# A change to a kernel

A Trainium2 kernel in raw Bass. Each change is traced through the code before it is run; then its result is given, and at the end why.

## The inputs

The reference program's inputs, by name, type and shape:

~~~text
x: float32 [3125, 256]
src: int32 [53125]
dst: int32 [53125]
edge_attr_128: float32 [53125, 128]
edge_weight: float32 [53125]
L0_gnn_Wn: float32 [256, 256]
L0_gnn_bn: float32 [256]
L0_gnn_We: float32 [256, 128]
L0_gnn_be: float32 [256]
L0_gnn_attn: float32 [1, 1, 256]
L0_ffn_Wg: float32 [256, 8]
L0_ffn_bg: float32 [8]
L0_ffn_W1: float32 [8, 256, 512]
L0_ffn_b1: float32 [8, 512]
L0_ffn_W2: float32 [8, 512, 256]
L0_ffn_b2: float32 [8, 256]
L1_gnn_W: float32 [256, 256]
L1_gnn_bias: float32 [256]
L1_gnn_gamma: float32 [256]
L1_gnn_beta: float32 [256]
L1_ffn_W_gat: float32 [256, 16]
L1_ffn_att_src: float32 [4, 4]
L1_ffn_att_dst: float32 [4, 4]
L1_ffn_b_gat: float32 [16]
L1_ffn_ln_gamma: float32 [16]
L1_ffn_ln_beta: float32 [16]
L1_ffn_W1: float32 [4, 256, 512]
L1_ffn_b1: float32 [4, 512]
L1_ffn_W2: float32 [4, 512, 256]
L1_ffn_b2: float32 [4, 256]
L1_ffn_edge_index: int32 [2, 32768]
~~~

## The kernel

This version passes the check below. Parts that the changes do not touch are left out, as marked.

~~~python
import itertools
import math
from contextlib import ExitStack
import concourse.bass as bass
import concourse.mybir as mybir
import numpy as np
F32, BF16, I32, U32 = mybir.dt.float32, mybir.dt.bfloat16, mybir.dt.int32, mybir.dt.uint32
ALU = mybir.AluOpType
ACT = mybir.ActivationFunctionType
AX = mybir.AxisListType
P = 128
N = 3125
# ... lines 13 to 21 left out
BG = 6
NCP = NC + BG
RING = 4
KB = -(-NC // BG) + 1
# ... lines 26 to 39 left out
GRING = 16
AHEAD = 6
SELF = 1 << 14
EBLOCKS = NC // BG + 1 + NT
ES = EBLOCKS * BG
# ... lines 45 to 50 left out
def emit_layernorm_project(nc, S, tag, w, n_out, keep_xT, sink, table=None, table_sb=None, before=None):
# ... lines 52 to 55 left out
    with ExitStack() as ctx:
        sb = lambda n, s, d: ctx.enter_context(nc.sbuf_tensor(tag + n, s, d))
# ... lines 58 to 66 left out
        def _(v):
            if before is not None:
                before(v)
            v.sem_inc(sunk, U)
            with v.Fori(0, OUT) as o:
# ... lines 72 to 90 left out
        def _(act):
            nc.scalar.preload_act_table(ACT.Sqrt)
            act.sem_inc(xt_ready, U)
            with act.Fori(0, OUT) as o:
# ... lines 95 to 97 left out
                for i in range(U):
                    act.wait_ge(transposed, (o + 1) * U + i + 1)
                    ins = nc.scalar.copy(xT[:, i, :], tp[:, i % SLOTS, 0:D])
                    if keep_xT:
                        ins = nc.scalar.copy(S.xnT[:, :, bass.ds(o * (U * P) + i * P, P)],
# ... lines 103 to 105 left out
        def _(pe):
            for each in (transposed, projected):
                pe.sem_inc(each, U)
            with pe.Fori(0, OUT) as o:
# ... lines 110 to 126 left out
        if table is not None:
            @block.sync
            def _(sp):
                rows = table.rearrange("(t p) d -> p t d", p=P)
                width = table.shape[1]
                with sp.Fori(0, OUT) as o:
# ... lines 133 to 136 left out
def emit_setup(nc, S, A):
# ... lines 138 to 141 left out
    with ExitStack() as ctx:
        sb = lambda n, s, d: ctx.enter_context(nc.sbuf_tensor("su_" + n, s, d))
# ... lines 144 to 148 left out
        be = sb("be", [P, KD], F32)
        dsti = sb("dsti", [P, NCP], I32)
        tilei = sb("tilei", [P, NCP], I32)
# ... lines 152 to 159 left out
        spj = sb("spj", [P, NC], I32)
# ... lines 161 to 188 left out
        def _(v):
# ... lines 190 to 235 left out
            nc.vector.tensor_scalar(starts[:], S.iota[:, 0:KB], float(BG), None, ALU.mult)
            nc.vector.tensor_scalar(cnt[:, 1:2], ends[:, 1:2], -1.0, float(NC), ALU.mult, ALU.add)
            v.drain()
            nc.vector.tensor_scalar(cnt[:, 1:2], cnt[:, 1:2], float(NC - BG), None, ALU.min)
# ... lines 240 to 272 left out
def emit_edge_scores(nc, S, A, scatter, rec, rec_dram):
# ... lines 274 to 277 left out
    with ExitStack() as ctx:
        sb = lambda n, s, d: ctx.enter_context(nc.sbuf_tensor("es_" + n, s, d))
# ... lines 280 to 286 left out
        posi, lanei = sb("posi", [P, NC], I32), sb("lanei", [P, NC], I32)
# ... lines 288 to 296 left out
        GB = BG * P
# ... lines 298 to 300 left out
        def _(sp):
            sp.wait_ge(filled, 1)
            sp.dma_start(rec_dram.rearrange("(p c) r -> p c r", p=P), S.erec_sb[:]).then_inc(emptied, 16)
            with sp.Fori(0, NPIECE // 2) as o:
# ... lines 305 to 313 left out
        def _(pool):
# ... lines 315 to 317 left out
            issued = itertools.count()
# ... lines 319 to 325 left out
        def _(v):
# ... lines 327 to 336 left out
            v.sem_inc(read, 2)
            v.sem_inc(tile_read, 1)
# ... lines 339 to 372 left out
            with v.Fori(0, NPIECE // 2) as o:
# ... lines 374 to 377 left out
                    rank_tile(o * 3 + i)
                    if i == 1:
                        rank_tile(o * 3 + 2)
                    v.wait_ge(mm, 2 * o + i + 1)
                    c = o * (2 * PIECE) + i * PIECE
                    nc.vector.tensor_tensor(
                        picked[:].rearrange("p (a c) t -> p a (c t)", a=2), ps[i][:, 0:2, 0:HALF * NT],
                        S.src_tile[:, bass.ds(c, PIECE), :].rearrange("p (a c) t -> p a (c t)", a=2), ALU.mult)
                    v.drain()
                    nc.vector.tensor_reduce(S.score[:, bass.ds(c, PIECE)], picked[:], AX.X, ALU.add)
                    v.drain()
                    nc.vector.tensor_tensor(S.score[:, bass.ds(c, PIECE)], S.score[:, bass.ds(c, PIECE)],
                                            ps[i][:, 2, 0:PIECE], ALU.add)
                    v.drain().then_inc(read, 1)
            with v.Fori(NT - 1, NT) as t:
                rank_tile(t)
            v.drain()
            nc.vector.tensor_copy(S.eranges[:], row[:])
            nc.vector.tensor_copy(posi[:], pos[:])
            v.drain()
            nc.vector.tensor_scalar(lanei[:], posi[:], P - 1, None, ALU.bitwise_and)
            v.drain()
            nc.vector.tensor_scalar(posi[:], posi[:], 7, None, ALU.logical_shift_right)
            nc.vector.tensor_copy(part[:], lanei[:])
            v.drain()
            nc.vector.tensor_copy(pos[:], posi[:])
            v.drain()
            nc.vector.scalar_tensor_tensor(part[:], part[:], float(ES), pos[:], ALU.mult, ALU.add)
            v.drain()
            nc.vector.tensor_copy(rec[:, 1:NC + 1, 0], part[:])
            nc.vector.memset(S.score[:, NC:NCP], 0.0)
            nc.vector.tensor_scalar(S.score[:, 0:NC], S.score[:, 0:NC], S.bias_attn[:, 0:1], None, ALU.add)
            v.drain()
            nc.vector.tensor_scalar(picked[:, 0:17, :].rearrange("p c t -> p (c t)")[:, 0:NC], S.score[:, 0:NC], 0.01, None, ALU.mult)
            v.drain()
            nc.vector.tensor_tensor(S.score[:, 0:NC], S.score[:, 0:NC],
                                    picked[:, 0:17, :].rearrange("p c t -> p (c t)")[:, 0:NC], ALU.max)
            v.drain()
        @block.tensor
        def _(pe):
            def rank_tile(t):
                pe.wait_ge(tile_read, t + 1)
                counts = tile_hot[:, bass.ds(t, 1), :].rearrange("p a c -> p (a c)")
                nc.tensor.matmul(psr[:, 0:NC], trib[:], counts, start=True, stop=True)
                nc.tensor.matmul(pst[:, 0:NC], onesb[:], counts, start=True, stop=True).then_inc(ranked, 1)
            pe.wait_ge(split, 1)
            pe.wait_ge(hots, 1)
            with pe.Fori(0, NPIECE // 2) as o:
                for i in range(2):
                    rank_tile(o * 3 + i)
                    pe.wait_ge(read, 2 * o + i + 1)
                    pe.wait_ge(arrived[i], 32 * o + 32)
                    for c in range(PIECE):
                        nc.tensor.matmul(ps[i][:, 2, c:c + 1], ea[:, i, c * P:(c + 1) * P], S.we_attn[:, 0:1],
                                         start=True, stop=True).then_inc(step, 1)
                    if i == 1:
                        rank_tile(o * 3 + 2)
                    pe.wait_ge(hot, 2 * o + i + 1)
                    for c in range(PIECE):
                        for k in range(3):
                            ins = nc.tensor.matmul(ps[i][:, c // HALF, (c % HALF) * NT:(c % HALF + 1) * NT],
                                                   onehot[:, i, c * P:(c + 1) * P], parts[:, k, :],
                                                   start=(k == 0), stop=(k == 2))
                        ins.then_inc(step if c < PIECE - 1 else mm, 1)
            with pe.Fori(NT - 1, NT) as t:
                rank_tile(t)
def tile_range(nc, eng, S, t):
    word = eng.value_load(S.ranges[0:1, bass.ds(t, 1)], min_val=2 * PACK, max_val=NT * KB * PACK)
    return eng.snap(word // PACK), eng.snap(word % PACK)
def chunk_of(nc, eng, g, g0, c0):
    return eng.snap(nc.s_assert_within(c0 + (g - g0) * BG, 0, NC, skip_runtime_bounds_check_because=
                                       "a tile's blocks end within a block of its last chunk"))
def slot_of(nc, eng, g, blocks, size):
    return eng.snap(nc.s_assert_within(g * size, 0, (blocks - 1) * size, skip_runtime_bounds_check_because=
                                       "whole blocks of all tiles are at most so many"))
def emit_aggregate(nc, S, tag, table, softmax):
    sem = S.sem
    gathered = [sem(f"{tag}_g{i}") for i in range(BG)]
    indexed, agg_done, masked, weighed = sem(tag + "_idx"), sem(tag + "_agg"), sem(tag + "_msk"), sem(tag + "_w")
    best, best_t, negs, negs_w, closed, evac = (sem(f"{tag}_{n}") for n in ("best", "bestT", "negs", "negsW", "closed", "evac"))
# ... lines 458 to 464 stand in the diff
        ne = sb("ne", [P, BG, P], F32)
        mb = sb("mb", [P, BG, P], F32)
        top = sb("top", [P, BG // 2, P], F32)
        top1 = sb("top1", [P, P], F32)
        m = sb("m", [P, 1], F32)
        diag = sb("diag", [P, P], F32)
        negm = sb("negm", [P, P], F32)
        rden = sb("rden", [P, 1], F32)
        relu = sb("relu", [P, D], F32)
        ps = ctx.enter_context(nc.psum_tensor(tag + "ps", [P, 2 * 512], F32))
        psT = ctx.enter_context(nc.psum_tensor(tag + "psT", [P, 512], F32))
        psM = ctx.enter_context(nc.psum_tensor(tag + "psM", [P, 512], F32))
        block = ctx.enter_context(nc.Block())
        source = S.src if softmax else S.esource
        class Tiles:
            def __init__(self, eng, who):
                self.eng = eng
                self.start, self.stop, self.first = (eng.alloc_register(f"{tag}_{who}_{n}") for n in ("start", "stop", "first"))
                eng.reg_mov(self.stop, 0)
            def load(self, t):
                if softmax:
                    self.next, self.next_first = tile_range(nc, self.eng, S, t)
                else:
                    self.next = self.eng.value_load(S.eranges[0:1, bass.ds(t + 1, 1)], min_val=0, max_val=EBLOCKS)
            def step(self):
                self.eng.reg_mov(self.start, self.stop)
                self.eng.reg_mov(self.stop, self.next)
                if softmax:
                    self.eng.reg_mov(self.first, self.next_first)
                    self.block, self.at = self.eng.snap(self.start), self.eng.snap(self.first)
            def blocks(self):
                return self.eng.Fori(self.start, self.stop)
            def first_block(self):
                return self.eng.Fori(self.block, self.block + 1)
            def other_blocks(self):
                return self.eng.Fori(self.block + 1, self.stop)
            def chunk(self, g):
                if softmax:
# ... lines 503 to 529 stand in the diff
            def find_max(t):
                pe.wait_ge(best, t + 1)
                nc.tensor.transpose(psT[:, 0:P], top1[:], S.ident[:]).then_inc(best_t, 1)
            def spread_max(t):
                pe.wait_ge(negs, t + 1)
                nc.tensor.matmul(psM[:, 0:P], S.ones[:, 0:P], diag[:], start=True, stop=True).then_inc(negs_w, 1)
            def open_tile(t):
                tiles.load(t)
                tiles.step()
                pe.wait_ge(evac, t + 1)
                nc.tensor.matmul(sum_of(t), S.zeros[0:1, 0:P], S.iota[0:1, 0:width], start=True, stop=False)
            def add_blocks(t, blocks):
                with blocks as g:
                    for i in range(BG):
                        pe.wait_ge(gathered[i], g * 16 + 16)
                        pe.wait_ge(weighed, (g + RING - 1) * BG + i + 2)
                        nc.tensor.matmul(sum_of(t), w[:, i, :], rows[:, i, 0:width],
                                         start=False, stop=False).then_inc(agg_done, 1)
            def close_tile(t):
                nc.tensor.matmul(sum_of(t), S.zeros[0:1, 0:P], S.iota[0:1, 0:width],
                                 start=False, stop=True).then_inc(closed, 1)
            if softmax:
                find_max(0)
                spread_max(0)
                with pe.Fori(0, NT - 1) as t:
                    find_max(t + 1)
                    open_tile(t)
                    add_blocks(t, tiles.first_block())
                    spread_max(t + 1)
                    add_blocks(t, tiles.other_blocks())
                    close_tile(t)
                open_tile(NT - 1)
                add_blocks(NT - 1, tiles.blocks())
                close_tile(NT - 1)
            else:
                with pe.Fori(0, NT) as t:
                    open_tile(t)
                    add_blocks(t, tiles.blocks())
                    close_tile(t)
        if not softmax:
            @block.vector
            def _(v):
                v.sem_inc(weighed, (RING - 1) * BG + 1)
                v.sem_inc(evac, 2)
                tiles = Tiles(v, "v")
                with v.Fori(0, NT) as t:
                    tiles.load(t)
                    tiles.step()
# ... lines 578 to 584 stand in the diff
                    nc.vector.tensor_tensor(S.agg[:, bass.ds(t * D, D)], ps[:, bass.ds(t % 2 * 512, D)], S.bias_row[:], ALU.add
                                            ).then_inc(evac, 1)
            @block.scalar
            def _(act):
# ... lines 589 to 594 stand in the diff
            v.sem_inc(evac, 2)
            ahead, middle, tiles = Tiles(v, "scan"), Tiles(v, "mid"), Tiles(v, "v")
            def pass_on():
                tiles.next, tiles.next_first = middle.stop, middle.first
                tiles.step()
                middle.next, middle.next_first = ahead.stop, ahead.first
                middle.step()
            def mask(to, t, c, i):
                nc.vector.tensor_scalar(to[:, i, :], S.iota[:, bass.ds(t * P, P)], S.dstf[:, bass.ds(c + i, 1)], -BIG,
                                        ALU.not_equal, ALU.mult)
            def scan(t):
                ahead.load(t)
                ahead.step()
                nc.vector.memset(top[:], -BIG)
                v.drain()
                with ahead.blocks() as g:
                    c = ahead.chunk(g)
                    for i in range(BG):
                        mask(mb, t, c, i)
                    v.drain()
                    for i in range(BG):
                        if i == BG // 2:
                            v.drain()
                        nc.vector.scalar_tensor_tensor(top[:, i % (BG // 2), :], mb[:, i, :], S.score[:, bass.ds(c + i, 1)],
                                                       top[:, i % (BG // 2), :], ALU.add, ALU.max)
                    v.drain()
                nc.vector.tensor_reduce(top1[:], top[:].rearrange("p i n -> p n i"), AX.X, ALU.max).then_inc(best, 1)
            def negate_max(t):
                v.wait_ge(best_t, t + 1)
                nc.vector.tensor_reduce(m[:], psT[:, 0:P], AX.X, ALU.max)
                v.drain()
                nc.vector.tensor_scalar(m[:], m[:], -0.1 * BIG, -1.0, ALU.max, ALU.mult)
                v.drain()
                nc.vector.tensor_scalar(diag[:], S.ident[:], m[:, 0:1], None, ALU.mult).then_inc(negs, 1)
            def keep_max(t):
                v.wait_ge(negs_w, t + 1)
                nc.vector.tensor_copy(negm[:], psM[:, 0:P])
                v.drain()
            def mask_blocks(t, blocks):
                with blocks as g:
                    c = tiles.chunk(g)
                    nc.vector.tensor_tensor(ne[:], S.iota[:, bass.ds(t * P, P)].unsqueeze(1).to_broadcast([P, BG, P]),
                                            S.dstf[:, bass.ds(c, BG)].unsqueeze(2).to_broadcast([P, BG, P]), ALU.not_equal)
                    v.drain()
                    v.wait_ge(weighed, g * BG + 1)
                    nc.vector.scalar_tensor_tensor(nb[:, bass.ds(g % RING, 1), :, :].rearrange("p a i n -> p (a i) n"), ne[:], -BIG,
                                                   negm[:].unsqueeze(1).to_broadcast([P, BG, P]), ALU.mult, ALU.add
                                                   ).then_inc(masked, 1)
                    v.drain()
            def finish_tile(t, n):
                at = t % 2 * 512
                v.wait_ge(closed, n)
                nc.vector.tensor_scalar(rden[:], ps[:, bass.ds(at + D, 1)], 1e-16, None, ALU.add)
                v.drain()
                nc.vector.reciprocal(rden[:], rden[:])
                v.drain()
                nc.vector.tensor_scalar(relu[:], ps[:, bass.ds(at, D)], rden[:, 0:1], 0.0, ALU.mult, ALU.max).then_inc(evac, 1)
                v.drain()
                nc.vector.tensor_tensor(S.x[:, bass.ds(t * D, D)], S.x[:, bass.ds(t * D, D)], relu[:], ALU.add)
            scan(0)
            negate_max(0)
            middle.next, middle.next_first = ahead.stop, ahead.first
            middle.step()
            scan(1)
            pass_on()
            keep_max(0)
            mask_blocks(0, tiles.first_block())
            negate_max(1)
            mask_blocks(0, tiles.other_blocks())
            scan(2)
            with v.Fori(1, NT - 2) as t:
                pass_on()
                keep_max(t)
                mask_blocks(t, tiles.first_block())
                negate_max(t + 1)
                mask_blocks(t, tiles.other_blocks())
                finish_tile(t - 1, t)
                scan(t + 2)
            pass_on()
            keep_max(NT - 2)
            mask_blocks(NT - 2, tiles.first_block())
            negate_max(NT - 1)
            mask_blocks(NT - 2, tiles.other_blocks())
            finish_tile(NT - 3, NT - 2)
            pass_on()
            keep_max(NT - 1)
            mask_blocks(NT - 1, tiles.blocks())
            finish_tile(NT - 2, NT - 1)
            finish_tile(NT - 1, NT)
            v.drain()
        @block.scalar
        def _(act):
            nc.scalar.preload_act_table(ACT.Exp)
            act.sem_inc(weighed, (RING - 1) * BG + 1)
            tiles = Tiles(act, "act")
            with act.Fori(0, NT) as t:
                tiles.load(t)
                tiles.step()
                with tiles.blocks() as g:
                    c = tiles.chunk(g)
# ... lines 695 to 702 stand in the diff
        return
    if k < 2 * KH:
        pool.wait_ge(up_done, group * 2 * KH + k + 1)
    else:
        pool.wait_ge(down_done, U + group * U + k - 2 * KH + 1)
def emit_experts(nc, S, tag, A, n_experts, gate, beside=()):
    sem = S.sem
    PER = 2 * KH
    HALVES = ((0, 3), (3, U))
    W1, b1, W2, b2 = A[tag + "_W1"], A[tag + "_b1"], A[tag + "_W2"], A[tag + "_b2"]
    arrived1, arrived2, small, live1, live2 = (sem(f"{tag}_{n}") for n in ("w1", "w2", "small", "live1", "live2"))
    up_done, hid_ready, down_done, added = (sem(f"{tag}_{n}") for n in ("up", "hid", "down", "add"))
    with ExitStack() as ctx:
        sb = lambda n, s, d: ctx.enter_context(nc.sbuf_tensor(tag + n, s, d))
        w1, next1 = sb("w1", [P, KD, H0], F32), sb("w1n", [P, KD, H0], F32)
        w2, next2 = sb("w2", [P, KH, D], F32), sb("w2n", [P, KH, D], F32)
        bias1, bias_now = sb("b1", [P, n_experts, KH], F32), sb("b1now", [P, KH], F32)
        hid = [sb(f"hid{i}", [P, KH, (b - a) * P], F32) for i, (a, b) in enumerate(HALVES)]
        b2_rows = sb("b2", [P, n_experts, D], F32)
        up = [ctx.enter_context(nc.psum_tensor(f"{tag}up{i}", [P, 512], F32)) for i in range(2)]
        down = [ctx.enter_context(nc.psum_tensor(f"{tag}dn{i}", [P, 512], F32)) for i in range(U)]
        block = ctx.enter_context(nc.Block())
        def add_tiles(v, e, g):
            x_of = lambda j: S.x[:, bass.ds(g * (U * D) + j * D, D)]
            gate_of = lambda j: gate[:, bass.ds(g * U + j, 1), bass.ds(e, 1)].rearrange("p a b -> p (a b)")
            for j in range(U):
                nc.vector.scalar_tensor_tensor(x_of(j), b2_rows[:, bass.ds(e, 1), :].rearrange("p a d -> p (a d)"), gate_of(j),
                                               x_of(j), ALU.mult, ALU.add)
            v.drain()
            for j in range(U):
                v.wait_ge(down_done, U + (e * OUT + g) * U + j + 1)
                nc.vector.scalar_tensor_tensor(x_of(j), down[j][:, 0:D], gate_of(j), x_of(j), ALU.mult, ALU.add).then_inc(added, 1)
            v.drain()
        @block.sync
        def _(sp):
            def load(e):
                sp.dma_start(next1[:], W1[bass.ds(e, 1), :, :].rearrange("a (k p) h -> p (a k) h", p=P)).then_inc(arrived1, 16)
            def load2(e):
                sp.dma_start(next2[:], W2[bass.ds(e, 1), :, :].rearrange("a (k p) d -> p (a k) d", p=P)).then_inc(arrived2, 16)
            load(0)
            load2(0)
            with nc.allow_non_contiguous_dma(reason="biases, one element to a partition"):
                sp.dma_start(bias1[:], b1.rearrange("e (k p) -> p e k", p=P)).then_inc(small, 16)
            sp.dma_start(b2_rows[:], b2.unsqueeze(0).to_broadcast([P, n_experts, D])).then_inc(small, 16)
            with sp.Fori(1, n_experts) as e:
                sp.wait_ge(live1, e)
                load(e)
                sp.wait_ge(live2, e)
                load2(e)
            for scatter in beside:
                scatter.finish(sp)
        if beside:
            @block.gpsimd
            def _(pool):
                total = sum(scatter.last - scatter.first for scatter in beside)
                issued = itertools.count()
                def pace(pool):
                    wait_for_event(pool, next(issued) * n_experts * OUT * (PER + U) // total, up_done, down_done)
                for scatter in beside:
                    scatter.run(pool, pace)
        @block.tensor
        def _(pe):
            pe.sem_inc(down_done, U)
            with nc.Fori(0, n_experts, engines=[pe.engine], head_slot={pe.engine: 0}) as e:
                with pe.Fori(0, OUT) as g:
                    turn = e * OUT + g
                    pe.wait_ge(live1, e + 1)
                    for half, (a, b) in enumerate(HALVES):
                        size = (b - a) * P
                        for m in range(KH):
                            q = half * KH + m
                            pe.wait_ge(hid_ready, turn * PER + q + 1)
                            for k in range(KD):
                                ins = nc.tensor.matmul(up[q % 2][:, 0:size], w1[:, k, m * P:(m + 1) * P],
                                                       S.xnT[:, k, bass.ds(g * (U * P) + a * P, size)],
                                                       start=(k == 0), stop=(k == KD - 1))
                            ins.then_inc(up_done, 1)
                    pe.wait_ge(live2, e + 1)
                    for half, (a, b) in enumerate(HALVES):
                        pe.wait_ge(hid_ready, turn * PER + (half + 1) * KH + 2)
                        for j in range(a, b):
                            pe.wait_ge(added, turn * U + j + 1)
                            for k in range(KH):
                                ins = nc.tensor.matmul(down[j][:, 0:D], hid[half][:, k, (j - a) * P:(j - a + 1) * P],
# ... lines 787 to 789 left out
        def _(act):
            nc.scalar.preload_act_table(ACT.Gelu)
            act.sem_inc(hid_ready, 2)
            act.wait_ge(small, 32)
            with act.Fori(0, n_experts) as e:
                act.wait_ge(down_done, U + e * NT)
                act.wait_ge(arrived2, e * 16 + 16)
                nc.scalar.copy(w2[:], next2[:]).then_inc(live2, 1)
                nc.scalar.copy(bias_now[:].unsqueeze(1), bias1[:, bass.ds(e, 1), :])
                act.drain()
                with act.Fori(0, OUT) as g:
                    turn = e * OUT + g
                    for half, (a, b) in enumerate(HALVES):
                        act.wait_ge(down_done, turn * U + b)
                        for m in range(KH):
                            q = half * KH + m
                            act.wait_ge(up_done, turn * PER + q + 1)
                            nc.scalar.activation(hid[half][:, m, :], up[q % 2][:, 0:(b - a) * P], ACT.Gelu,
                                                 bias=bias_now[:, m:m + 1]).then_inc(hid_ready, 1)
        @block.vector
        def _(v):
# ... lines 811 to 814 left out
            v.sem_inc(added, U)
# ... lines 816 to 818 left out
            with v.Fori(0, n_experts - 1) as e:
                with v.Fori(0, OUT - 1) as g:
                    add_tiles(v, e, g)
                weights_over(e + 1)
                with v.Fori(OUT - 1, OUT) as g:
                    add_tiles(v, e, g)
            with v.Fori(n_experts - 1, n_experts) as e:
                with v.Fori(0, OUT) as g:
# ... lines 827 to 844 left out
        sb = lambda n, s, d: ctx.enter_context(nc.sbuf_tensor("t2" + n, s, d))
# ... lines 846 to 859 left out
        sb = lambda n, s, d: ctx.enter_context(nc.sbuf_tensor("bn" + n, s, d))
# ... lines 861 to 909 left out
class Scatter:
# ... lines 911 to 915 left out
    def run(self, pool, pace):
        R = self.rec.shape[2]
        for c in range(self.first, self.last):
# ... lines 919 to 922 left out
            pool.indirect_dma_start(self.rec_dram, bass.IndirectOffsetOnAxis(ap=self.rec[:, c + 1, 0:1], axis=0),
# ... lines 924 to 931 left out
def emit_sort_edges(nc, S, A):
# ... lines 933 to 939 left out
    with ExitStack() as ctx:
        sb = lambda n, s, d: ctx.enter_context(nc.sbuf_tensor("so_" + n, s, d))
        srci, dsti, part_i = (sb(n, [P, GC], I32) for n in ("src", "dst", "parti"))
# ... lines 943 to 945 left out
        before = sb("before", [P, NT, GC + 1], F32)
# ... lines 947 to 1115 left out
        def _(act):
            nc.scalar.preload_act_table(ACT.Relu)
            for b in range(GC // B1):
                act.wait_ge(counted, b + 1)
                nc.scalar.copy(before[:, :, 1 + b * B1:1 + (b + 1) * B1],
# ... lines 1121 to 1127 left out
def emit_gate_and_experts(nc, S, A, out):
    sem = S.sem
    gathered = [sem(f"gt_g{i}") for i in range(GRING)]
# ... lines 1131 to 1136 left out
    J, H = GJ, HEADS
# ... lines 1138 to 1140 left out
    with ExitStack() as ctx:
        sb = lambda n, s, d: ctx.enter_context(nc.sbuf_tensor("gt_" + n, s, d))
        source, flag = sb("source", [P, J], I32), sb("flag", [P, J], I32)
# ... lines 1144 to 1182 left out
        def _(sp):
# ... lines 1184 to 1192 left out
            with sp.Fori(1, NE1) as e:
# ... lines 1194 to 1211 left out
        def _(pool):
            pool.wait_ge(unpacked, 1)
            for j in range(J):
                turn, lane = divmod(j, GRING)
                if turn:
                    pool.wait_ge(gathered[lane], 16 * turn)
                wait_for_event(pool, j * NE1 * OUT * (PER + U) // J, up_done, down_done)
                pool.indirect_dma_start(land[:, j, :], None, S.table_gat,
                                        bass.IndirectOffsetOnAxis(ap=source[:, j:j + 1], axis=0)).then_inc(gathered[lane], 16)
            pool.wait_ge(saved, 16)
            for t in range(NT):
# ... lines 1223 to 1225 left out
                pool.indirect_dma_start(sums[:, t, :], None, S.gstate,
                                        bass.IndirectOffsetOnAxis(ap=S.gend[:, t:t + 1], axis=0)).then_inc(drawn[lane], 16)
        @block.vector
        def _(v):
# ... lines 1230 to 1241 left out
            nc.vector.tensor_scalar(source[:], S.rec_sb[:, :, 0], SELF - 1, None, ALU.bitwise_and)
# ... lines 1243 to 1253 left out
            v.sem_inc(taken, U)
# ... lines 1255 to 1257 left out
            with v.Fori(0, NE1 - 1) as e:
                with v.Fori(0, OUT - 1) as g:
                    take_tiles(e, g)
                weights_over(e + 1)
                with v.Fori(OUT - 1, OUT) as g:
# ... lines 1263 to 1276 left out
            for i in range(GRING):
                v.wait_ge(gathered[i], 16 * ((J - i + GRING - 1) // GRING))
# ... lines 1279 to 1382 left out
            for g in range(OUT):
# ... lines 1384 to 1389 left out
                v.sem_inc(tiled, 1)
        @block.scalar
        def _(act):
            nc.scalar.preload_act_table(ACT.Gelu)
            act.sem_inc(hid_ready, 2)
            act.wait_ge(small, 32)
            with act.Fori(0, NE1) as e:
                act.wait_ge(down_done, U + e * NT)
                act.wait_ge(arrived2, e * 16 + 16)
                nc.scalar.copy(w2, next2).then_inc(live2, 1)
                nc.scalar.copy(bias_now[:].unsqueeze(1), bias1[:, bass.ds(e, 1), :])
                act.drain()
                with act.Fori(0, OUT) as g:
                    turn = e * OUT + g
                    for half, (a, b) in enumerate(HALVES):
                        act.wait_ge(down_done, turn * U + b)
                        for m in range(KH):
                            q = half * KH + m
                            act.wait_ge(up_done, turn * PER + q + 1)
                            nc.scalar.activation(hid[half][:, m, :], up[q % 2][:, 0:(b - a) * P], ACT.Gelu,
# ... lines 1410 to 1419 left out
        def _(pe):
            pe.sem_inc(down_done, U)
            with nc.Fori(0, NE1, engines=[pe.engine], head_slot={pe.engine: 0}) as e:
                with pe.Fori(0, OUT) as g:
                    turn = e * OUT + g
                    pe.wait_ge(live1, e + 1)
                    for half, (a, b) in enumerate(HALVES):
                        size = (b - a) * P
                        for m in range(KH):
                            q = half * KH + m
# ... lines 1430 to 1436 left out
                    for half, (a, b) in enumerate(HALVES):
                        pe.wait_ge(hid_ready, turn * PER + (half + 1) * KH + 2)
                        for j in range(a, b):
                            pe.wait_ge(taken, turn * U + j + 1)
                            for k in range(KH):
                                ins = nc.tensor.matmul(down[j][:, 0:D], hid[half][:, k, (j - a) * P:(j - a + 1) * P],
# ... lines 1443 to 1452 left out
def build_kernel(nc, A, out):
    with ExitStack() as ctx:
# ... lines 1455 to 1464 left out
        def sb(n, s, d, c=ctx):
            return c.enter_context(nc.sbuf_tensor("k_" + n, s, d))
# ... lines 1467 to 1473 left out
        S.gend = sb("gend", [P, NT], I32)
        S.rec_sb = sb("rec", [P, GJ, 1], I32)
# ... lines 1476 to 1479 left out
        S.src = sb_edges("src", [P, NCP], I32)
        S.dstf, S.ew, S.score, S.srct = (sb_edges(n, [P, NCP], F32) for n in ("dstf", "ew", "score", "srct"))
        S.ranges = sb_edges("ranges", [P, NT], I32)
        S.erec_sb = sb_edges("erec", [P, ES, 3], I32)
        S.esource, S.elane, S.eweight = (sb_edges(n, [P, ES], d) for n, d in (("esource", I32), ("elane", F32), ("eweight", F32)))
        S.eranges = sb_edges("eranges", [P, NT + 1], I32)
        S.lane_row = dram("lane_row", [NC * P], BF16)
        recg = sb_edges("recg", [P, GREC + 1, 2], I32)
        S.recg = recg
        rec_dram = dram("records", [P * GREC, 1], I32)
        S.glane_row, S.gtile_row = dram("glane_row", [GE], BF16), dram("gtile_row", [GE], BF16)
        S.gstate = dram("gstate", [GSLOTS, GROW], F32)
        rece = sb_edges("rece", [P, NC + 1, 4], I32)
        erec_dram = dram("erecords", [P * ES, 3], I32)
# ... lines 1494 to 1636 left out
~~~

## The check

Each version is built for the chip and then run in the instruction-level simulator with its race detector on. The run must end, and the outputs must be finite and agree with the reference within bounds. A version can fail by a data race, a semaphore race, a deadlock, NaN or inf, wrong values, a read of memory that it has not written, or a refusal by the build. The simulator fills memory that was never written with NaN and refuses most reads of bytes that still belong to an earlier tile.

## Change 1, to the kernel above

~~~diff
--- before.py
+++ after.py
@@ -458,7 +458,7 @@
     width = D + 1 if softmax else D
     with ExitStack() as ctx:
         sb = lambda n, s, d: ctx.enter_context(nc.sbuf_tensor(tag + n, s, d))
-        idx = sb("idx", [P, BG], I32)
+        idx = sb("idx", [P, 2 * BG], I32)
         rows = sb("rows", [P, BG, TW], F32)
         w = sb("w", [P, BG, P], F32)
         nb = sb("nb", [P, RING, BG, P], F32)
@@ -503,27 +503,39 @@
                     return chunk_of(nc, self.eng, g, self.block, self.at)
                 return slot_of(nc, self.eng, g, EBLOCKS, BG)
         def put_indices(act, g, c):
-            for i in range(BG):
-                act.wait_ge(agg_done, g * BG + i + 1)
-                nc.scalar.copy(idx[:, i:i + 1], source[:, bass.ds(c + i, 1)]).then_inc(indexed, 1)
+            act.wait_ge(agg_done, g * BG + 1)
+            nc.scalar.copy(idx[:, bass.ds(g % 2 * BG, BG)], source[:, bass.ds(c, BG)]).then_inc(indexed, 1)
         @block.gpsimd
         def _(pool):
             if softmax:
                 total = tile_range(nc, pool, S, NT - 1)[0]
             else:
                 total = pool.value_load(S.eranges[0:1, NT:NT + 1], min_val=1, max_val=EBLOCKS)
-            count = pool.alloc_register(tag + "_count")
-            pool.reg_mov(count, 0)
-            with pool.Fori(0, total) as g:
+            pairs = pool.snap((pool.snap(total) + 1) // 2)
+            count, block_count = pool.alloc_register(tag + "_count"), pool.alloc_register(tag + "_blocks")
+            pool.reg_mov(count, 1)
+            pool.reg_mov(block_count, 0)
+            def gather_block(half):
+                pool.reg_add(block_count, block_count, 1)
+                pool.wait_ge(indexed, 1)
+                pool.wait_ge(indexed, block_count)
                 for i in range(BG):
                     pool.reg_add(count, count, 1)
-                    pool.wait_ge(indexed, 1)
-                    pool.wait_ge(indexed, count)
+                    pool.wait_ge(agg_done, 1)
+                    pool.wait_ge(agg_done, count)
                     pool.indirect_dma_start(rows[:, i, 0:TW], None, table,
-                                            bass.IndirectOffsetOnAxis(ap=idx[:, i:i + 1], axis=0)).then_inc(gathered[i], 16)
+                                            bass.IndirectOffsetOnAxis(ap=idx[:, half * BG + i:half * BG + i + 1], axis=0)
+                                            ).then_inc(gathered[i], 16)
+            with pool.Fori(0, pairs):
+                for half in range(2):
+                    gather_block(half)
+            landed = pool.snap(pairs * 32)
+            for i in range(BG):
+                pool.wait_ge(gathered[i], 16)
+                pool.wait_ge(gathered[i], landed)
         @block.tensor
         def _(pe):
-            pe.sem_inc(agg_done, BG)
+            pe.sem_inc(agg_done, BG + 1)
             tiles = Tiles(pe, "pe")
             def sum_of(t):
                 return ps[:, bass.ds(t % 2 * 512, width)]
@@ -578,7 +590,7 @@
                     with tiles.blocks() as g:
                         c = tiles.chunk(g)
                         for i in range(BG):
-                            v.wait_ge(agg_done, g * BG + i + 1)
+                            v.wait_ge(agg_done, g * BG + i + 2)
                             nc.vector.tensor_scalar(w[:, i, :], S.iota[:, 0:P], S.elane[:, bass.ds(c + i, 1)],
                                                     S.eweight[:, bass.ds(c + i, 1)], ALU.is_equal, ALU.mult).then_inc(weighed, 1)
                     v.wait_ge(closed, t + 1)
@@ -589,6 +601,7 @@
                 total = act.value_load(S.eranges[0:1, NT:NT + 1], min_val=1, max_val=EBLOCKS)
                 with act.Fori(0, total) as g:
                     put_indices(act, g, slot_of(nc, act, g, EBLOCKS, BG))
+                act.drain().then_inc(indexed, 1)
             return
         @block.vector
         def _(v):
@@ -695,8 +708,9 @@
                     put_indices(act, g, c)
                     act.wait_ge(masked, g + 1)
                     for i in range(BG):
-                        act.wait_ge(agg_done, g * BG + i + 1)
+                        act.wait_ge(agg_done, g * BG + i + 2)
                         nc.scalar.activation(w[:, i, :], nb[:, bass.ds(g % RING, 1), i, :].rearrange("p a n -> p (a n)"), ACT.Exp, bias=S.score[:, bass.ds(c + i, 1)]).then_inc(weighed, 1)
+            act.drain().then_inc(indexed, 1)
 def wait_for_event(pool, event, up_done, down_done):
     group, k = divmod(event - AHEAD, 2 * KH + U)
     if group < 0:
~~~

### Trace

1. Hunks in order.
- `idx` goes from `[P, BG]` to `[P, 2 * BG]` I32, 24 bytes more per partition.
- `put_indices` becomes one wait on `agg_done` and one six-column scalar copy into half `g % 2`, with one `indexed` increment per block.
- The pool loop runs over `pairs`, two blocks a trip. It counts blocks for `indexed` and columns for `agg_done`, gathers from `idx[:, half * BG + i]`, and waits on every `gathered[i]` at the end.
- The PE seed of `agg_done` goes from 6 to 7.
- The vector waits for `w` (edge case) and the scalar waits for `w` (softmax case) go from `+ 1` to `+ 2`.
- `act.drain().then_inc(indexed, 1)` is added after the scalar loop in both cases.

2. Value of `agg_done`. The seed is 7 and each matmul adds 1, so matmul (g, i) brings it to 7 + 6g + i + 1. A wait for matmul (g-1, i) therefore needs 7 + 6g - 6 + i + 1 = 6g + i + 2. The two shifted waits, `g * BG + i + 2`, are exactly that. For g=0 the values run 2..7 and the seed meets them all. For g=1, i=0 the wait is 8, reached by matmul (0,0). So `w[:, i, :]` is rewritten only after its reader has finished.

3. Does the pool protect `rows`? The index copy no longer waits per column, so the pool must. `count` starts at 1 and `reg_add` precedes the wait, so block g column i waits for 1 + 6g + i + 1 = 6g + i + 2.
- Block 0 waits for 2..7, met by the seed.
- Block 1 waits for 8..13, which are matmuls (0,0)..(0,5).
- Block 10, column 3 waits for 65. Matmul (9,3) gives 7 + 54 + 3 + 1 = 65.

The gather into `rows[:, i, 0:TW]` follows the matmul that read the column. That matmul waited for `gathered[i]` at `g * 16 + 16`. Hence at most one DMA per `gathered[i]` is in flight, and no partial counts of two DMAs mix. The Trainium skill's DMA page warns about that sharing; it does not occur here.

4. Does the index copy overwrite indices still being read? Block g writes half g%2, last read by the gathers of block g-2. The wait is `g * BG + 1`. Subtracting the seed leaves 6g - 6 matmuls, which are all of blocks 0..g-2.
- g=0 waits for 1 and g=1 waits for 7, both met by the seed.
- g=2 waits for 13, reached by matmul (0,5), the last of block 0.

MATMULs complete in program order by the skill's TensorE page, and each had waited for the full 16 of its gather. So all six DMAs that read half 0 are finished. While g=1 is being copied, gathers of block 0 read columns 0..5 and the copy writes 6..11, which are disjoint bytes.

5. Do the halves agree? The scalar uses `g % 2 * BG`. The pool's trip p handles blocks 2p and 2p+1 with half 0 and half 1. Both start at 0, since `eng.reg_mov(self.stop, 0)` makes the first tile start at block 0 and each later tile start at the previous stop. Parity therefore continues across tiles. The pool waits for `indexed` at `block_count` = g+1 and the scalar gives one increment per block on the copy itself, so completion is what is signalled.

6. Even total, say 60. Then `pairs` = 61 // 2 = 30, giving 60 gathers per column. The last `indexed` wait is 60. The drain's 61st increment meets no wait. It comes from the same engine as the others and after them, so it cannot stand in for a missing copy. `landed` = 960 = 60 × 16.

7. Odd total, say 61. Then `pairs` = 31 and 62 blocks are gathered, one too many.
- The extra block is g=61, half 1, and waits for `indexed` ≥ 62. The scalar makes 61 copies and then the drain's increment, 62 in all. Without the drain this would hang; the added line closes it in both branches.
- It then waits for `agg_done` at 6·61 + i + 2 = 368..373. The final value is 7 + 366 = 373, so every wait is met, the last one exactly.
- It reads columns 6..11, which hold block 59's indices, valid rows of `table`.
- It writes `rows` after the last matmuls have read them.

Could half 1 be unwritten? Only with a total of 1. In the softmax branch the word for the last tile has `min_val=2 * PACK`, so at least 2 blocks. In the edge branch the bound is only 1, but N=3125 nodes need 25 tiles of 128, and blocks covering all tiles' edges run to dozens. Half 1 has been written.

8. Does the extra DMA outlive the block? No PE wait covers it. The pool waits for `gathered[i]` at `landed` = 31·32 = 992, which is 62·16. Every byte has landed before the pool reaches the end of the block and the memory is given up.

9. Circular waits. The scalar in the softmax case: `put_indices(g)` needs block g-2 finished, then `masked` g+1, then matmul (g-1, i). The pool for (g, i) needs indices g and matmul (g-1, i). The PE for (g, i) needs gather (g, i) and weight (g, i). All dependencies point to earlier blocks or to earlier stages of the same one. The vector's `weighed` wait at `g * BG + 1` is unchanged. `find_max` and `spread_max` add nothing to `agg_done`. In the edge case the scalar only writes indices and the vector makes weights, with the same arithmetic. The final drain needs only the scalar's own work. No cycle is found.

10. Bounds and operands. `source[:, bass.ds(c, BG)]` in the softmax case has c at most NC, ending at NC + 6 = NCP, the width of `S.src`. The edge case has c at most (EBLOCKS-1)·6, ending at ES. These are the same columns that the six single copies read, so no new unwritten byte is touched. The destination starts at 0 or 6 and ends at 6 or 12. The I32 copy on the scalar engine is exact for these node indices. Both operands are in SBUF.

11. Builder matters. `pool.snap((pool.snap(total) + 1) // 2)` resembles `word // PACK`, and `g % 2 * BG` resembles `t % 2 * 512`. The register wait preceded by a constant wait is the form already used for `indexed`. `pairs` is at least 1, so the loop runs. The extra register and the snaps add some pressure on the pool's registers. The register total is not printed and stays a small residual risk.

12. Semaphore races. `agg_done` is incremented only by the PE, `indexed` only by the scalar, and each `gathered[i]` only by serial gathers. More engines wait on `agg_done` now, but a wait consumes nothing.

13. Weighing. The riskiest new access is the surplus gather on an odd total: it writes `rows` and reads an old half of `idx`. It is closed by `pool.wait_ge(agg_done, count)` before it, the drain's increment that lets it run, and `pool.wait_ge(gathered[i], landed)` after it. The early copy into the other half is closed by `act.wait_ge(agg_done, g * BG + 1)` with the seed of 7. No fault is left in the printed lines, so the forecast is a pass.

Verdict before the run: it passes the check (chance of passing: 89 in 100).

### Result

The version passed the check. It also gave the right result on a Trainium2 chip.

## Why change 1 passed

A near version failed with a semaphore race:

~~~text
SemaphoreRace: Activation (I-5721) increments semaphore 160:a0_idx from 77 to 78 and is not ordered after Pool (I-4403)'s wait for it >= 77, which can be met by Activation (I-5601) (incremented it to 77) and also by this update: on hardware the wait may pass after either.
~~~

From that version to this one:

~~~diff
--- before.py
+++ after.py
@@ -602,5 +602,5 @@
                 with act.Fori(0, total) as g:
                     put_indices(act, g, slot_of(nc, act, g, EBLOCKS, BG))
-                act.sem_inc(indexed, 1)
+                act.drain().then_inc(indexed, 1)
             return
         @block.vector
@@ -711,5 +711,5 @@
                         act.wait_ge(agg_done, g * BG + i + 2)
                         nc.scalar.activation(w[:, i, :], nb[:, bass.ds(g % RING, 1), i, :].rearrange("p a n -> p (a n)"), ACT.Exp, bias=S.score[:, bass.ds(c + i, 1)]).then_inc(weighed, 1)
-            act.sem_inc(indexed, 1)
+            act.drain().then_inc(indexed, 1)
 def wait_for_event(pool, event, up_done, down_done):
     group, k = divmod(event - AHEAD, 2 * KH + U)
~~~

The weakest place is the extra increment of `indexed`. The pool gathers in pairs, so an odd total needs one count beyond the last copy. The message's values 77 and 78 fit a total of 77 blocks and 39 pairs; I-5601 is then likely the copy of the last block, and Pool's wait for 77 guards that block's gathers.

In the near version `act.sem_inc(indexed, 1)` supplied the 78th count. The Trainium skill's PSUM page says that a sequencer-only semaphore operation waits for earlier instructions to be dispatched, not completed. The increment can therefore land while the last copy is in flight, take 76 to 77, and let Pool gather with the indices that block 74 left in that half of `idx`. The message states the rule: a wait for 77 could be met by either update.

`act.drain().then_inc(indexed, 1)` closes it. Drain waits until the engine is idle, so the copy's own increment has landed first, and 77 always means that the copy is complete. Both branches end with this line. The name `a0_idx` belongs to the softmax branch. Even with the total even, the early count could stand in for the last copy (not run).

The other risks close as counted: the seed of 7, `agg_done` at `g * BG + 1` for the halves, and `landed` for the surplus gather.

The trace in hindsight. The forecast was right, but the deciding property was credited to a wrong cause.

Step 6 is false where it says "It comes from the same engine as the others and after them, so it cannot stand in for a missing copy": the near version's `sem_inc` also came from that engine after the copies, and raced. What holds is that drain waits for completion.

Step 12 rests on the same gap, since a single incrementing engine does not exclude the race. Step 7 finds the needed extra count, yet credits the drain only with preventing a hang.

Recounted and sound: 65 for block 10 column 3, 368 to 373, and 992. Step 7's "dozens" of edge blocks was a guess. The pass settles step 11's doubt about registers.

To carry over. When a change adds a trailing increment to a semaphore that engine instructions also raise, check that it fires on completion of those instructions (on a drain, say) or after the waits that count their increments, and not merely after them in program order.
